# Pair-interaction tower in raw Bass: operand source of the embedding hi/lo split, transpose-bank release, and product ring depth

A Trainium2 kernel in raw Bass, reviewed for correctness before it was run.

## The reference

~~~python
import numpy as np
import jax
import jax.numpy as jnp
def _softmax(x, axis=-1):
    return jax.nn.softmax(x, axis=axis)
def _gelu(x):
    return jax.nn.gelu(x, approximate=True)
def _silu(x):
    return jax.nn.silu(x)
def _sigmoid(x):
    return jax.nn.sigmoid(x)
def _layernorm(x, axis=-1, eps=1e-05):
    m = jnp.mean(x, axis=axis, keepdims=True)
    v = jnp.var(x, axis=axis, keepdims=True)
    return (x - m) / jnp.sqrt(v + eps)
def _scatter_add(tgt, idx, src, axis=0):
    return tgt.at[idx].add(src)
def _segment_sum(src, seg, n):
    return jax.ops.segment_sum(src, seg, n)
kernel_name = 'mk_dlrm_tower_d1_rec_r8_edc466'
def setup_inputs(seed: int=0):
    np.random.seed(seed)
    _w = jnp.asarray
    def _rec_inputs():
        import jax
        import jax.numpy as jnp
        _tk = jax.random.key(seed)
        dense_ctx = jax.random.normal(jax.random.fold_in(_tk, 190), (2048, 16), jnp.float32)
        ids = jnp.stack([jax.random.randint(jax.random.fold_in(_tk, 200 + f), (2048,), 0, v, jnp.int32) for f, v in enumerate([12500, 1000, 12500, 1250, 1250, 12500, 12500, 12500, 1250, 1000, 12500, 12500, 1000, 1250, 125000, 12500, 12500, 1250, 12500, 1250, 1000, 125000, 1000, 12500, 1250, 1000, 12500, 1000, 1250, 12500, 12500, 12500])], axis=1)
        tbl_0 = 0.05 * jax.random.normal(jax.random.fold_in(_tk, 500 + 0), (12500, 64), jnp.float32)
        tbl_1 = 0.05 * jax.random.normal(jax.random.fold_in(_tk, 500 + 1), (1000, 64), jnp.float32)
        tbl_2 = 0.05 * jax.random.normal(jax.random.fold_in(_tk, 500 + 2), (12500, 64), jnp.float32)
        tbl_3 = 0.05 * jax.random.normal(jax.random.fold_in(_tk, 500 + 3), (1250, 64), jnp.float32)
        tbl_4 = 0.05 * jax.random.normal(jax.random.fold_in(_tk, 500 + 4), (1250, 64), jnp.float32)
        tbl_5 = 0.05 * jax.random.normal(jax.random.fold_in(_tk, 500 + 5), (12500, 64), jnp.float32)
        tbl_6 = 0.05 * jax.random.normal(jax.random.fold_in(_tk, 500 + 6), (12500, 64), jnp.float32)
        tbl_7 = 0.05 * jax.random.normal(jax.random.fold_in(_tk, 500 + 7), (12500, 64), jnp.float32)
        tbl_8 = 0.05 * jax.random.normal(jax.random.fold_in(_tk, 500 + 8), (1250, 64), jnp.float32)
        tbl_9 = 0.05 * jax.random.normal(jax.random.fold_in(_tk, 500 + 9), (1000, 64), jnp.float32)
        tbl_10 = 0.05 * jax.random.normal(jax.random.fold_in(_tk, 500 + 10), (12500, 64), jnp.float32)
        tbl_11 = 0.05 * jax.random.normal(jax.random.fold_in(_tk, 500 + 11), (12500, 64), jnp.float32)
        tbl_12 = 0.05 * jax.random.normal(jax.random.fold_in(_tk, 500 + 12), (1000, 64), jnp.float32)
        tbl_13 = 0.05 * jax.random.normal(jax.random.fold_in(_tk, 500 + 13), (1250, 64), jnp.float32)
        tbl_14 = 0.05 * jax.random.normal(jax.random.fold_in(_tk, 500 + 14), (125000, 64), jnp.float32)
        tbl_15 = 0.05 * jax.random.normal(jax.random.fold_in(_tk, 500 + 15), (12500, 64), jnp.float32)
        tbl_16 = 0.05 * jax.random.normal(jax.random.fold_in(_tk, 500 + 16), (12500, 64), jnp.float32)
        tbl_17 = 0.05 * jax.random.normal(jax.random.fold_in(_tk, 500 + 17), (1250, 64), jnp.float32)
        tbl_18 = 0.05 * jax.random.normal(jax.random.fold_in(_tk, 500 + 18), (12500, 64), jnp.float32)
        tbl_19 = 0.05 * jax.random.normal(jax.random.fold_in(_tk, 500 + 19), (1250, 64), jnp.float32)
        tbl_20 = 0.05 * jax.random.normal(jax.random.fold_in(_tk, 500 + 20), (1000, 64), jnp.float32)
        tbl_21 = 0.05 * jax.random.normal(jax.random.fold_in(_tk, 500 + 21), (125000, 64), jnp.float32)
        tbl_22 = 0.05 * jax.random.normal(jax.random.fold_in(_tk, 500 + 22), (1000, 64), jnp.float32)
        tbl_23 = 0.05 * jax.random.normal(jax.random.fold_in(_tk, 500 + 23), (12500, 64), jnp.float32)
        tbl_24 = 0.05 * jax.random.normal(jax.random.fold_in(_tk, 500 + 24), (1250, 64), jnp.float32)
        tbl_25 = 0.05 * jax.random.normal(jax.random.fold_in(_tk, 500 + 25), (1000, 64), jnp.float32)
        tbl_26 = 0.05 * jax.random.normal(jax.random.fold_in(_tk, 500 + 26), (12500, 64), jnp.float32)
        tbl_27 = 0.05 * jax.random.normal(jax.random.fold_in(_tk, 500 + 27), (1000, 64), jnp.float32)
        tbl_28 = 0.05 * jax.random.normal(jax.random.fold_in(_tk, 500 + 28), (1250, 64), jnp.float32)
        tbl_29 = 0.05 * jax.random.normal(jax.random.fold_in(_tk, 500 + 29), (12500, 64), jnp.float32)
        tbl_30 = 0.05 * jax.random.normal(jax.random.fold_in(_tk, 500 + 30), (12500, 64), jnp.float32)
        tbl_31 = 0.05 * jax.random.normal(jax.random.fold_in(_tk, 500 + 31), (12500, 64), jnp.float32)
        _rk = jax.random.fold_in(_tk, 7)
        W_top1 = 0.0606339 * jax.random.normal(jax.random.fold_in(_tk, 801), (272, 512), jnp.float32)
        W_top2 = 0.0441942 * jax.random.normal(jax.random.fold_in(_tk, 802), (512, 256), jnp.float32)
        W_top3 = 0.0625 * jax.random.normal(jax.random.fold_in(_tk, 803), (256, 1), jnp.float32)
        b_top1 = jnp.zeros((512,), jnp.float32)
        b_top2 = jnp.zeros((256,), jnp.float32)
        return (dense_ctx, ids, tbl_0, tbl_1, tbl_2, tbl_3, tbl_4, tbl_5, tbl_6, tbl_7, tbl_8, tbl_9, tbl_10, tbl_11, tbl_12, tbl_13, tbl_14, tbl_15, tbl_16, tbl_17, tbl_18, tbl_19, tbl_20, tbl_21, tbl_22, tbl_23, tbl_24, tbl_25, tbl_26, tbl_27, tbl_28, tbl_29, tbl_30, tbl_31, W_top1, b_top1, W_top2, b_top2, W_top3)
    dense_ctx, ids, tbl_0, tbl_1, tbl_2, tbl_3, tbl_4, tbl_5, tbl_6, tbl_7, tbl_8, tbl_9, tbl_10, tbl_11, tbl_12, tbl_13, tbl_14, tbl_15, tbl_16, tbl_17, tbl_18, tbl_19, tbl_20, tbl_21, tbl_22, tbl_23, tbl_24, tbl_25, tbl_26, tbl_27, tbl_28, tbl_29, tbl_30, tbl_31, W_top1, b_top1, W_top2, b_top2, W_top3 = _rec_inputs()
    def _L0_rec_setup():
        import jax, jax.numpy as jnp
        import numpy as np
        EMB_DIM = 64
        NUM_FIELDS = 32
        NUM_PAIRS = NUM_FIELDS * (NUM_FIELDS - 1) // 2
        D1 = 256
        BATCH = 256
        key = jax.random.key(seed)
        k1, k2, k3 = jax.random.split(key, 3)
        feat_emb = jax.random.normal(k1, (BATCH, NUM_FIELDS, EMB_DIM), dtype=jnp.float32)
        lim_k = float(np.sqrt(6.0 / (EMB_DIM + EMB_DIM)))
        kernel = jax.random.uniform(k2, (EMB_DIM, NUM_PAIRS, EMB_DIM), minval=-lim_k, maxval=lim_k, dtype=jnp.float32)
        lim_w = float(np.sqrt(6.0 / (NUM_PAIRS + D1)))
        W = jax.random.uniform(k3, (D1, NUM_PAIRS), minval=-lim_w, maxval=lim_w, dtype=jnp.float32)
        b = jnp.zeros((D1,), dtype=jnp.float32)
        return {'feat_emb': feat_emb, 'kernel': kernel, 'W': W, 'b': b}
    _L0_rec_all = _L0_rec_setup()
    _L0_rec_in = {k: v for k, v in _L0_rec_all.items() if k in ('kernel', 'W', 'b')}
    del _L0_rec_all
    return {'dense_ctx': dense_ctx, 'ids': ids, 'tbl_0': tbl_0, 'tbl_1': tbl_1, 'tbl_2': tbl_2, 'tbl_3': tbl_3, 'tbl_4': tbl_4, 'tbl_5': tbl_5, 'tbl_6': tbl_6, 'tbl_7': tbl_7, 'tbl_8': tbl_8, 'tbl_9': tbl_9, 'tbl_10': tbl_10, 'tbl_11': tbl_11, 'tbl_12': tbl_12, 'tbl_13': tbl_13, 'tbl_14': tbl_14, 'tbl_15': tbl_15, 'tbl_16': tbl_16, 'tbl_17': tbl_17, 'tbl_18': tbl_18, 'tbl_19': tbl_19, 'tbl_20': tbl_20, 'tbl_21': tbl_21, 'tbl_22': tbl_22, 'tbl_23': tbl_23, 'tbl_24': tbl_24, 'tbl_25': tbl_25, 'tbl_26': tbl_26, 'tbl_27': tbl_27, 'tbl_28': tbl_28, 'tbl_29': tbl_29, 'tbl_30': tbl_30, 'tbl_31': tbl_31, 'W_top1': W_top1, 'b_top1': b_top1, 'W_top2': W_top2, 'b_top2': b_top2, 'W_top3': W_top3, 'L0_rec_kernel': _L0_rec_in['kernel'], 'L0_rec_W': _L0_rec_in['W'], 'L0_rec_b': _L0_rec_in['b']}
def reference(dense_ctx, ids, tbl_0, tbl_1, tbl_2, tbl_3, tbl_4, tbl_5, tbl_6, tbl_7, tbl_8, tbl_9, tbl_10, tbl_11, tbl_12, tbl_13, tbl_14, tbl_15, tbl_16, tbl_17, tbl_18, tbl_19, tbl_20, tbl_21, tbl_22, tbl_23, tbl_24, tbl_25, tbl_26, tbl_27, tbl_28, tbl_29, tbl_30, tbl_31, W_top1, b_top1, W_top2, b_top2, W_top3, L0_rec_kernel, L0_rec_W, L0_rec_b):
    import jax
    import jax.numpy as jnp
    def _L0_rec_ref(feat_emb, kernel, W, b):
        import jax, jax.numpy as jnp
        import numpy as np
        EMB_DIM = 64
        NUM_FIELDS = 32
        NUM_PAIRS = NUM_FIELDS * (NUM_FIELDS - 1) // 2
        D1 = 256
        BATCH = 256
        num_fields = feat_emb.shape[1]
        rows, cols = np.triu_indices(num_fields, k=1)
        p = feat_emb[:, rows, :]
        q = feat_emb[:, cols, :]
        pij = jnp.einsum('bpe,dpe,bpd->bp', p, kernel, q)
        return pij @ W.T + b
    e = jnp.stack([tbl_0[ids[:, 0]], tbl_1[ids[:, 1]], tbl_2[ids[:, 2]], tbl_3[ids[:, 3]], tbl_4[ids[:, 4]], tbl_5[ids[:, 5]], tbl_6[ids[:, 6]], tbl_7[ids[:, 7]], tbl_8[ids[:, 8]], tbl_9[ids[:, 9]], tbl_10[ids[:, 10]], tbl_11[ids[:, 11]], tbl_12[ids[:, 12]], tbl_13[ids[:, 13]], tbl_14[ids[:, 14]], tbl_15[ids[:, 15]], tbl_16[ids[:, 16]], tbl_17[ids[:, 17]], tbl_18[ids[:, 18]], tbl_19[ids[:, 19]], tbl_20[ids[:, 20]], tbl_21[ids[:, 21]], tbl_22[ids[:, 22]], tbl_23[ids[:, 23]], tbl_24[ids[:, 24]], tbl_25[ids[:, 25]], tbl_26[ids[:, 26]], tbl_27[ids[:, 27]], tbl_28[ids[:, 28]], tbl_29[ids[:, 29]], tbl_30[ids[:, 30]], tbl_31[ids[:, 31]]], axis=1)
    z = _L0_rec_ref(e, L0_rec_kernel, L0_rec_W, L0_rec_b)
    z = z.reshape(z.shape[0], -1)
    h = jnp.concatenate([z, dense_ctx], axis=1)
    h = jnp.maximum(h @ W_top1 + b_top1, 0.0)
    h = jnp.maximum(h @ W_top2 + b_top2, 0.0)
    y = h @ W_top3
    return y
_drawn_inputs = setup_inputs
def setup_inputs(seed=0):
    import zlib
    import numpy as np
    out = dict(_drawn_inputs(seed))
    spreads = {'b_top1': (0.0, 0.1), 'b_top2': (0.0, 0.1), 'L0_rec_b': (0.0, 0.1)}
    factors = {'tbl_0': 3.315,
     'tbl_1': 3.028,
     'tbl_2': 3.277,
     'tbl_3': 3.129,
     'tbl_4': 3.495,
     'tbl_5': 3.306,
     'tbl_6': 3.106,
     'tbl_7': 3.179,
     'tbl_8': 3.274,
     'tbl_9': 2.909,
     'tbl_10': 3.265,
     'tbl_11': 3.041,
     'tbl_12': 3.141,
     'tbl_13': 3.235,
     'tbl_14': 3.106,
     'tbl_15': 3.204,
     'tbl_16': 3.382,
     'tbl_17': 3.158,
     'tbl_18': 3.296,
     'tbl_19': 2.921,
     'tbl_20': 3.072,
     'tbl_21': 3.363,
     'tbl_22': 3.569,
     'tbl_23': 2.911,
     'tbl_24': 3.365,
     'tbl_25': 2.944,
     'tbl_26': 3.168,
     'tbl_27': 3.373,
     'tbl_28': 3.32,
     'tbl_29': 3.346,
     'tbl_30': 3.191,
     'tbl_31': 3.218}
    for name, (base, spread) in spreads.items():
        noise = np.random.default_rng([zlib.crc32(name.encode()), seed]).standard_normal(out[name].shape)
        drawn = base * np.exp(spread * noise) if base else spread * noise
        out[name] = jnp.asarray(drawn.astype(out[name].dtype))
    for name, factor in factors.items():
        out[name] = (out[name] * factor).astype(out[name].dtype)
    return out
~~~

## The kernel before

This version failed with a data race:

~~~text
PsumBankConflict: PSUM bank conflict (core 0): DVE READ(transposed) and the earlier Activation READ(transposed) both use PSUM bank 4, partitions 0-31, and nothing orders them: the earlier instruction is Activation instruction #13 and engine DVE is only synchronized with Activation instructions through #12. Two engines may not access one 2048-byte PSUM bank within the same 32-partition quadrant at the same time, reads included and whether or not their bytes overlap (here partitions 0-127 on Activation and 0-127 on DVE): the bank is one single-ported RAM per partition and the hardware does not arbitrate. On trn2 the NEFF runs to completion and NRT reports TRAINIUM_NC_ERROR_TYPE_PSUM_COLLISION (NRT_EXEC_COMPLETED_WITH_ERR, code 1004), a colliding read can return corrupted data and a colliding Activation or DVE write is mostly dropped; measured for every pairing of a PE write, an Activation read or write and a DVE read or write in one block, clean across quadrants and across banks. Order the two with a semaphore wait, or put them on different banks. (neuron-cc's scheduler fences such pairs, in a pass concourse does not run; Tile serializes the accesses to each PSUM bank.)
Prior Instruction I-1294 : ACT Activation out=[dt.float32@emb_t_set:[[8192, 128], [1, 512]]] in=[dt.float32@transposed_set:[[1024, 128], [1, 512]], 0, 1, 0] func=ActivationFunctionType.Copy  update:S[s_emb_t]++1
[cut]
~~~

~~~python
from contextlib import ExitStack
import concourse.bass as bass
from concourse import mybir
NUM_FIELDS = 32
EMB = 64
BATCH = 2048
NUM_PAIRS = NUM_FIELDS * (NUM_FIELDS - 1) // 2
DENSE = 16
D1 = 256
H1 = 512
H2 = 256
P = 128
CHUNK = 512
NCHUNKS = BATCH // CHUNK
TILES = CHUNK // P
NDOUBLES = NUM_FIELDS // 2
BLOCKS = [(c, j) for c in range(1, NUM_FIELDS) for j in range((c + 1) // 2)]
NBLOCKS = len(BLOCKS)
NQUADS = NBLOCKS // 4
GROUP = 64
NGROUPS = NBLOCKS // GROUP
GROUP_QUADS = GROUP // 4
FIRST_BLOCK = {c: next(n for n, b in enumerate(BLOCKS) if b[0] == c) for c in range(1, NUM_FIELDS)}
LAST_BLOCK = {c: max(n for n, b in enumerate(BLOCKS) if b[0] == c) for c in range(1, NUM_FIELDS)}
PIECE = 1024
PIECE_BLOCKS = PIECE // P
PIECES = NBLOCKS // PIECE_BLOCKS
K_SLOTS = 4
RAW_SLOTS = 3
M_SLOTS = 8
X_SLOTS = 3
T_BANKS = 4
TP_BANKS = 2
SUM_BANKS = 2
LEAD = 4
LAYER_TERMS = [NGROUPS] * 2 + [3] * 4 + [4] * 2 + [2]
NOUTS = len(LAYER_TERMS)
Z_OUTS, H1_OUTS, H2_OUTS = 2, 6, 8
def single(c, j):
    return 2 * j + 1 == c
def slot_pairs():
    def pair(r, c):
        return r * NUM_FIELDS - r * (r + 1) // 2 + c - r - 1
    slots = [0] * (2 * NBLOCKS)
    for n, (c, j) in enumerate(BLOCKS):
        at = (n // 64) * P + (n % 4) * 32 + 2 * ((n // 4) % 16)
        slots[at] = pair(2 * j, c)
        slots[at + 1] = slots[at] if single(c, j) else pair(2 * j + 1, c)
    return slots
def block_pairs():
    def pair(r, c):
        return r * NUM_FIELDS - r * (r + 1) // 2 + c - r - 1
    out = []
    for c, j in BLOCKS:
        out += [pair(2 * j, c), pair(2 * j if single(c, j) else 2 * j + 1, c)]
    return out
def prod_slot(n):
    return n // 4 % X_SLOTS
LAYER_PHASES = [(0, 1, 2), (3, 4, 5, 6), (7, 8)]
def layer_phase(k):
    return next(g for g, outs in enumerate(LAYER_PHASES) if k in outs)
def layer_bank(k):
    return (layer_phase(k) + 1) % SUM_BANKS
def turn_steps():
    tail = FIRST_BLOCK[NUM_FIELDS - 1]
    early = {tail + 1: [("transpose", 0)], tail + 3: [("split", 0)], tail + 5: [("transpose", 1)],
             tail + 7: [("split", 1)], tail + 9: [("transpose", 2)], tail + 11: [("split", 2)]}
    ahead = {0: [("transpose", 3), ("split", 3)]}
    for j in range(4, NDOUBLES):
        n = FIRST_BLOCK[2 * j - LEAD]
        ahead.setdefault(n, []).append(("transpose", j))
        ahead.setdefault(n + 2, []).append(("split", j))
    terms = {}
    for g, outs in enumerate(LAYER_PHASES):
        quad = g * GROUP_QUADS + 2
        for k in outs:
            for term in range(LAYER_TERMS[k]):
                terms[quad] = (k, term)
                quad += 1
    steps = []
    for back, blocks in ((1, range(tail, NBLOCKS)), (0, range(tail))):
        for n in blocks:
            for kind, j in (early if back else ahead).get(n, []):
                steps.append((kind, 0, j))
            steps.append(("block", back, n))
            if n % 4 == 3:
                quad = n // 4
                steps.append(("sum", back, quad - 1) if quad else ("sum", 1, NQUADS - 1))
                if not back and quad in terms:
                    steps.append(("layer", 1, terms[quad]))
    return steps
def first_turn_steps():
    steps = [("piece", 0, p) for p in range(K_SLOTS - 1)]
    p = K_SLOTS - 1
    for kind, back, n in turn_steps():
        if back:
            continue
        if kind == "block" and p < PIECES and n == (p - K_SLOTS + 1) * PIECE_BLOCKS + 2:
            steps.append(("piece", 0, p))
            p += 1
        steps.append((kind, back, n))
    while p < PIECES:
        steps.append(("piece", 0, p))
        p += 1
    return steps
def last_turn_steps():
    return [step for step in turn_steps() if step[1]]
def run_turns(engine, turn):
    turn(0, first_turn_steps())
    with engine.Fori(1, NCHUNKS) as i:
        turn(i, turn_steps())
    turn(NCHUNKS, last_turn_steps())
def wait(engine, semaphore, count):
    if not (isinstance(count, int) and count <= 0):
        engine.wait_ge(semaphore, count)
def build(nc, tables, ids, dense_t, kernel_blocks, w_slots, l0_b, w_top1, b_top1, w_top2, b_top2, w_top3, out):
    fp32 = mybir.dt.float32
    fp32r = mybir.dt.float32r
    i32 = mybir.dt.int32
    u32 = mybir.dt.uint32
    ALU = mybir.AluOpType
    ACT = mybir.ActivationFunctionType
    split_kernel = nc.dram_tensor("split_kernel", (PIECES, P, PIECE), fp32, kind="Internal").ap()
    with ExitStack() as ctx:
        def sb(name, shape, dt=fp32):
            return ctx.enter_context(nc.sbuf_tensor(name, shape, dt))
        def psum(name, shape):
            return ctx.enter_context(nc.psum_tensor(name, shape, fp32))
        def sem(name):
            return ctx.enter_context(nc.semaphore(name))
        k_ring = sb("k_ring", [P, K_SLOTS, PIECE], fp32r)
        k_raw = sb("k_raw", [EMB, RAW_SLOTS, PIECE])
        emb = sb("emb", [P, NDOUBLES, TILES, 2, EMB])
        emb_t = sb("emb_t", [P, NDOUBLES, CHUNK])
        parts = sb("parts", [P, TP_BANKS, 2, CHUNK], fp32r)
        mov = sb("mov", [P, M_SLOTS, 2, CHUNK], fp32r)
        prod = sb("prod", [P, X_SLOTS, 4, CHUNK])
        ids_sb = sb("ids_sb", [P, BATCH // P, NUM_FIELDS], i32)
        ids_now = sb("ids_now", [P, TILES, NUM_FIELDS], i32)
        ident = sb("ident", [P, P])
        pair_sel = sb("pair_sel", [P, 62])
        w_slots_sb = sb("w_slots_sb", [P, NGROUPS, D1])
        w1_sb = sb("w1_sb", [P, 2, H1])
        w1_dense_sb = sb("w1_dense_sb", [DENSE, H1])
        w2_sb = sb("w2_sb", [P, H1 // P, H2])
        w3_sb = sb("w3_sb", [P, H2 // P])
        l0_b_sb = sb("l0_b_sb", [P, D1 // P])
        b1_sb = sb("b1_sb", [P, H1 // P])
        b2_sb = sb("b2_sb", [P, H2 // P])
        dense_sb = sb("dense_sb", [DENSE, CHUNK])
        sums_sb = sb("sums_sb", [P, NGROUPS, CHUNK])
        h1_sb = sb("h1_sb", [P, H1 // P, CHUNK])
        zh2_sb = sb("zh2_sb", [P, 2, CHUNK])
        y_sb = sb("y_sb", [1, BATCH])
        bilinear = psum("bilinear", [P, T_BANKS, CHUNK])
        transposed = psum("transposed", [P, TP_BANKS, CHUNK])
        sums = psum("sums", [P, SUM_BANKS, CHUNK])
        s_ids = sem("s_ids")
        s_weights = sem("s_weights")
        s_consts = sem("s_consts")
        s_ident = sem("s_ident")
        s_ids_now = sem("s_ids_now")
        s_raw = [sem(f"s_raw{n}") for n in range(RAW_SLOTS)]
        s_k_hi = sem("s_k_hi")
        s_k_lo = sem("s_k_lo")
        s_k_stored = [sem(f"s_k_stored{n}") for n in range(K_SLOTS)]
        s_k_loaded = [sem(f"s_k_loaded{n}") for n in range(K_SLOTS)]
        s_gathered = [sem(f"s_gathered{f}") for f in range(NUM_FIELDS)]
        s_emb_open = sem("s_emb_open")
        s_transposed = sem("s_transposed")
        s_emb_t = sem("s_emb_t")
        s_hi = sem("s_hi")
        s_lo = sem("s_lo")
        s_mov = sem("s_mov")
        s_bilinear = sem("s_bilinear")
        s_prod = sem("s_prod")
        s_summed = sem("s_summed")
        s_sums_out = sem("s_sums_out")
        s_dense = sem("s_dense")
        s_layer = sem("s_layer")
        s_layer_out = sem("s_layer_out")
        s_stored = sem("s_stored")
        NMOV = NUM_FIELDS - 1
        block = ctx.enter_context(nc.Block())
        @block.sync
        def _(sp):
            sp.dma_start(ids_sb[:], ids.rearrange("(t p) f -> p t f", p=P)).then_inc(s_ids, 16)
            for p in range(PIECES + RAW_SLOTS):
                if p < PIECES:
                    wait(sp, s_k_lo, p - RAW_SLOTS + 1)
                    sp.dma_start(k_raw[:, p % RAW_SLOTS, :],
                                 kernel_blocks[:, p * PIECE:(p + 1) * PIECE]).then_inc(s_raw[p % RAW_SLOTS], 16)
                q = p - RAW_SLOTS
                if q >= 0:
                    sp.wait_ge(s_k_lo, q + 1)
                    sp.dma_start(split_kernel[q], k_ring[:, q % K_SLOTS, :].bitcast(fp32)).then_inc(
                        s_k_stored[q % K_SLOTS], 16)
            sp.dma_start(dense_sb[:], dense_t[:, 0:CHUNK]).then_inc(s_dense, 16)
            with sp.Fori(1, NCHUNKS) as i:
                for p in range(PIECES):
                    sp.wait_ge(s_bilinear, i * NBLOCKS + PIECE_BLOCKS * (p - K_SLOTS + 1))
                    sp.wait_ge(s_k_stored[p % K_SLOTS], 16 * (PIECES // K_SLOTS))
                    sp.dma_start(k_ring[:, p % K_SLOTS, :].bitcast(fp32), split_kernel[p]).then_inc(
                        s_k_loaded[p % K_SLOTS], 16)
                sp.wait_ge(s_layer, (i - 1) * NOUTS + H1_OUTS)
                sp.dma_start(dense_sb[:], dense_t[:, bass.ds(i * CHUNK, CHUNK)]).then_inc(s_dense, 16)
            sp.wait_ge(s_layer_out, NCHUNKS * NOUTS)
            sp.dma_start(out, y_sb[:]).then_inc(s_stored, 16)
            sp.wait_ge(s_stored, 16)
        @block.gpsimd
        def _(pool):
            pool.wait_ge(s_consts, 1)
            nc.gpsimd.affine_select(out=ident[:], in_=ident[:], compare_op=ALU.not_equal, fill=1.0,
                                    base=0, pattern=[[-1, P]], channel_multiplier=1).then_inc(s_ident, 1)
            pool.wait_ge(s_ids, 16)
            def gather_chunk(i):
                for f in range(NUM_FIELDS):
                    wait(pool, s_gathered[f], i * (16 * TILES))
                nc.gpsimd.tensor_copy(ids_now[:], ids_sb[:, bass.ds(i * TILES, TILES), :]).then_inc(s_ids_now, 1)
                pool.wait_ge(s_ids_now, i + 1)
                for f in range(NUM_FIELDS):
                    if f % 2 == 0:
                        wait(pool, s_transposed, (i - 1) * NDOUBLES + f // 2 + 1)
                        pool.sem_inc(s_emb_open, 1)
                    for t in range(TILES):
                        nc.gpsimd.indirect_dma_start(
                            emb[:, f // 2, t, f % 2, :], None, tables[f],
                            bass.IndirectOffsetOnAxis(ap=ids_now[:, t, f:f + 1].bitcast(u32), axis=0),
                        ).then_inc(s_gathered[f], 16)
            gather_chunk(0)
            with pool.Fori(1, NCHUNKS) as i:
                gather_chunk(i)
        @block.scalar
        def _(act):
            weights = (
                (w_slots_sb[:], w_slots.rearrange("(g p) n -> p g n", p=P)),
                (w1_sb[:], w_top1[0:D1, :].rearrange("(g p) n -> p g n", p=P)),
                (w1_dense_sb[:], w_top1[D1:D1 + DENSE, :]),
                (w2_sb[:], w_top2.rearrange("(g p) n -> p g n", p=P)),
                (w3_sb[:], w_top3),
                (l0_b_sb[:], l0_b),
                (b1_sb[:], b_top1),
                (b2_sb[:], b_top2),
            )
            for dst, src in weights:
                act.dma_start(dst, src).then_inc(s_weights, 16)
            act.wait_ge(s_weights, 16 * len(weights))
            def split_piece(p):
                slot = p % K_SLOTS
                act.wait_ge(s_raw[p % RAW_SLOTS], 16 * (p // RAW_SLOTS + 1))
                wait(act, s_bilinear, PIECE_BLOCKS * (p - K_SLOTS + 1))
                wait(act, s_k_stored[slot], 16 * (p // K_SLOTS))
                nc.scalar.activation(k_ring[0:EMB, slot, :], k_raw[:, p % RAW_SLOTS, :],
                                     ACT.Copy).then_inc(s_k_hi, 1)
            def transposed_out(i, j):
                bank = j % TP_BANKS
                act.wait_ge(s_transposed, i * NDOUBLES + j + 1)
                wait(act, s_mov, i * NMOV + 2 * (j - TP_BANKS) + 1)
                nc.scalar.activation(parts[:, bank, 0, :], transposed[:, bank, :], ACT.Copy).then_inc(s_hi, 1)
                wait(act, s_prod, (i - 1) * NBLOCKS + FIRST_BLOCK[NUM_FIELDS - 1] + j + 1)
                nc.scalar.activation(emb_t[:, j, :], transposed[:, bank, :], ACT.Copy).then_inc(s_emb_t, 1)
            def spread(i, j):
                bank = j % TP_BANKS
                act.wait_ge(s_hi, i * NDOUBLES + j + 1)
                act.wait_ge(s_lo, i * NDOUBLES + j + 1)
                for f in (2 * j, 2 * j + 1):
                    if f == 0:
                        continue
                    if f > M_SLOTS:
                        act.wait_ge(s_bilinear, i * NBLOCKS + LAST_BLOCK[f - M_SLOTS] + 1)
                    else:
                        old = f - M_SLOTS + NUM_FIELDS
                        wait(act, s_bilinear, (i - 1) * NBLOCKS + LAST_BLOCK.get(old, -1) + 1)
                    half = slice((f % 2) * EMB, (f % 2 + 1) * EMB)
                    nc.scalar.activation(mov[0:EMB, f % M_SLOTS, :, :], parts[half, bank, :, :].bitcast(fp32),
                                         ACT.Copy)
                    nc.scalar.activation(mov[EMB:P, f % M_SLOTS, :, :], parts[half, bank, :, :].bitcast(fp32),
                                         ACT.Copy).then_inc(s_mov, 1)
            def group_out(i, g):
                act.wait_ge(s_summed, i * NQUADS + GROUP_QUADS * (g + 1))
                if g == 0:
                    wait(act, s_layer, (i - 1) * NOUTS + Z_OUTS)
                nc.scalar.activation(sums_sb[:, g, :], sums[:, g % SUM_BANKS, :], ACT.Copy).then_inc(s_sums_out, 1)
            def layer_out(i, k):
                act.wait_ge(s_layer, i * NOUTS + k + 1)
                source = sums[:, layer_bank(k), :]
                if k < Z_OUTS:
                    nc.scalar.activation(zh2_sb[:, k, :], source, ACT.Identity,
                                         bias=l0_b_sb[:, k:k + 1]).then_inc(s_layer_out, 1)
                elif k < H1_OUTS:
                    m = k - Z_OUTS
                    nc.scalar.activation(h1_sb[:, m, :], source, ACT.Relu,
                                         bias=b1_sb[:, m:m + 1]).then_inc(s_layer_out, 1)
                elif k < H2_OUTS:
                    m = k - H1_OUTS
                    nc.scalar.activation(zh2_sb[:, m, :], source, ACT.Relu,
                                         bias=b2_sb[:, m:m + 1]).then_inc(s_layer_out, 1)
                else:
                    nc.scalar.activation(y_sb[:, bass.ds(i * CHUNK, CHUNK)], source[0:1, :],
                                         ACT.Copy).then_inc(s_layer_out, 1)
            def turn(now, steps):
                for kind, back, n in steps:
                    i = now - back
                    if kind == "piece":
                        split_piece(n)
                    elif kind == "transpose":
                        transposed_out(i, n)
                    elif kind == "split":
                        spread(i, n)
                    elif kind == "sum" and (n + 1) % GROUP_QUADS == 0:
                        group_out(i, n // GROUP_QUADS)
                    elif kind == "layer" and n[1] == LAYER_TERMS[n[0]] - 1:
                        layer_out(i, n[0])
            run_turns(act, turn)
        @block.vector
        def _(dve):
            nc.vector.memset(ident[:], 0.0).then_inc(s_consts, 1)
            nc.vector.memset(pair_sel[:], 0.0).then_inc(s_consts, 1)
            dve.wait_ge(s_consts, 2)
            nc.vector.memset(pair_sel[0:EMB, 30:31], 1.0).then_inc(s_consts, 1)
            nc.vector.memset(pair_sel[EMB:P, 31:32], 1.0).then_inc(s_consts, 1)
            def split_piece(p):
                slot = p % K_SLOTS
                dve.wait_ge(s_k_hi, p + 1)
                nc.vector.tensor_tensor(k_ring[EMB:P, slot, :], k_raw[:, p % RAW_SLOTS, :],
                                        k_ring[0:EMB, slot, :].bitcast(fp32), ALU.subtract).then_inc(s_k_lo, 1)
            def split_double(i, j):
                bank = j % TP_BANKS
                dve.wait_ge(s_hi, i * NDOUBLES + j + 1)
                nc.vector.tensor_tensor(parts[:, bank, 1, :], transposed[:, bank, :],
                                        parts[:, bank, 0, :].bitcast(fp32), ALU.subtract).then_inc(s_lo, 1)
            def multiply(i, n):
                c, j = BLOCKS[n]
                if n == FIRST_BLOCK[c]:
                    dve.wait_ge(s_emb_t, i * NDOUBLES + c // 2 + 1)
                if n % 4 == 0:
                    wait(dve, s_summed, i * NQUADS + n // 4 - X_SLOTS + 1)
                dve.wait_ge(s_bilinear, i * NBLOCKS + n + 1)
                nc.vector.tensor_tensor(prod[:, prod_slot(n), n % 4, :], bilinear[:, n % T_BANKS, :],
                                        emb_t[:, j, :], ALU.mult).then_inc(s_prod, 1)
            def turn(now, steps):
                for kind, back, n in steps:
                    i = now - back
                    if kind == "piece":
                        split_piece(n)
                    elif kind == "split":
                        split_double(i, n)
                    elif kind == "block":
                        multiply(i, n)
            run_turns(dve, turn)
        @block.tensor
        def _(pe):
            pe.wait_ge(s_consts, 4)
            pe.wait_ge(s_ident, 1)
            pe.wait_ge(s_weights, 16 * 8)
            def transpose_double(i, j):
                pe.wait_ge(s_gathered[2 * j], (i + 1) * (16 * TILES))
                pe.wait_ge(s_gathered[2 * j + 1], (i + 1) * (16 * TILES))
                wait(pe, s_emb_t, i * NDOUBLES + j - TP_BANKS + 1)
                wait(pe, s_lo, i * NDOUBLES + j - TP_BANKS + 1)
                for t in range(TILES):
                    last = nc.tensor.transpose(transposed[:, j % TP_BANKS, t * P:(t + 1) * P],
                                               emb[:, j, t, :, :], ident[:])
                last.then_inc(s_transposed, 1)
            def bilinear_block(now, i, n):
                c, j = BLOCKS[n]
                piece = n // PIECE_BLOCKS
                slot = piece % K_SLOTS
                if n % PIECE_BLOCKS == 0 or n == FIRST_BLOCK[NUM_FIELDS - 1]:
                    if isinstance(i, int) and i == 0:
                        pe.wait_ge(s_k_lo, piece + 1)
                    else:
                        pe.wait_ge(s_k_loaded[slot], ((i - 1) * (PIECES // K_SLOTS) + piece // K_SLOTS + 1) * 16)
                if n == FIRST_BLOCK[c]:
                    pe.wait_ge(s_mov, i * NMOV + c)
                wait(pe, s_prod, i * NBLOCKS + n - T_BANKS + 1)
                col = n % PIECE_BLOCKS * P
                for part in range(2):
                    last = nc.tensor.matmul(bilinear[:, n % T_BANKS, :], k_ring[:, slot, col:col + P],
                                            mov[:, c % M_SLOTS, part, :], start=part == 0, stop=part == 1)
                last.then_inc(s_bilinear, 1)
            def sum_quad(i, quad):
                g, pos = divmod(quad, GROUP_QUADS)
                if pos == 0:
                    wait(pe, s_sums_out, i * NGROUPS + g - SUM_BANKS + 1)
                    outs = sum(layer_phase(k) < g for k in range(NOUTS))
                    wait(pe, s_layer_out, (i - 1) * NOUTS + outs)
                pe.wait_ge(s_prod, i * NBLOCKS + 4 * quad + 4)
                for b in sorted(range(4), key=lambda b: single(*BLOCKS[4 * quad + b])):
                    rows = EMB if single(*BLOCKS[4 * quad + b]) else P
                    last = nc.tensor.matmul(sums[32 * b:32 * b + 32, g % SUM_BANKS, :],
                                            pair_sel[0:rows, 30 - 2 * pos:62 - 2 * pos],
                                            prod[0:rows, prod_slot(4 * quad), b, :],
                                            start=pos == 0, stop=pos == GROUP_QUADS - 1,
                                            tile_position=(0, 32 * b))
                last.then_inc(s_summed, 1)
            def layer(i, k, term):
                last_term = term == LAYER_TERMS[k] - 1
                if term == 0:
                    pe.wait_ge(s_sums_out, (i + 1) * NGROUPS + layer_phase(k))
                    if k:
                        pe.wait_ge(s_layer_out, i * NOUTS + k)
                if k < Z_OUTS:
                    weights, x = w_slots_sb[:, term, k * P:(k + 1) * P], sums_sb[:, term, :]
                elif k < H1_OUTS:
                    cols = slice((k - Z_OUTS) * P, (k - Z_OUTS + 1) * P)
                    if term == 0:
                        pe.wait_ge(s_dense, (i + 1) * 16)
                        weights, x = w1_dense_sb[:, cols], dense_sb[:]
                    else:
                        weights, x = w1_sb[:, term - 1, cols], zh2_sb[:, term - 1, :]
                elif k < H2_OUTS:
                    weights, x = w2_sb[:, term, (k - H1_OUTS) * P:(k - H1_OUTS + 1) * P], h1_sb[:, term, :]
                else:
                    weights, x = w3_sb[:, term:term + 1], zh2_sb[:, term, :]
                last = nc.tensor.matmul(sums[0:weights.shape[1], layer_bank(k), :], weights, x,
                                        start=term == 0, stop=last_term)
                if last_term:
                    last.then_inc(s_layer, 1)
            def turn(now, steps):
                for kind, back, n in steps:
                    i = now - back
                    if kind == "transpose":
                        transpose_double(i, n)
                    elif kind == "block":
                        bilinear_block(now, i, n)
                    elif kind == "sum":
                        sum_quad(i, n)
                    elif kind == "layer":
                        layer(i, *n)
            run_turns(pe, turn)
def kernel(**inputs):
    import numpy as np
    import concourse.bacc as bacc
    from concourse.bass_utils import run_bass_kernel_spmd
    nc = bacc.Bacc("TRN2", target_bir_lowering=False, num_devices=1)
    arrays = {}
    def give(name, a):
        a = np.ascontiguousarray(a)
        arrays[name] = a
        return nc.dram_tensor(name, a.shape, mybir.dt.from_np(a.dtype), kind="ExternalInput").ap()
    def columns(v):
        return np.asarray(v).reshape(-1, P).T
    tables = [give(f"table_{f}", inputs[f"tbl_{f}"]) for f in range(NUM_FIELDS)]
    ids = give("ids", inputs["ids"])
    dense_t = give("dense_t", np.asarray(inputs["dense_ctx"]).T)
    k = np.asarray(inputs["L0_rec_kernel"])
    kernel_blocks = give("kernel_blocks", k[:, block_pairs(), :].reshape(EMB, NBLOCKS * P))
    w_slots = give("w_slots", np.asarray(inputs["L0_rec_W"]).T[slot_pairs()])
    l0_b = give("l0_b", columns(inputs["L0_rec_b"]))
    w_top1 = give("w_top1", inputs["W_top1"])
    b_top1 = give("b_top1", columns(inputs["b_top1"]))
    w_top2 = give("w_top2", inputs["W_top2"])
    b_top2 = give("b_top2", columns(inputs["b_top2"]))
    w_top3 = give("w_top3", columns(inputs["W_top3"]))
    out = nc.dram_tensor("out", (1, BATCH), mybir.dt.float32, kind="ExternalOutput").ap()
    build(nc, tables, ids, dense_t, kernel_blocks, w_slots, l0_b, w_top1, b_top1, w_top2, b_top2, w_top3, out)
    r = run_bass_kernel_spmd(nc, [arrays], core_ids=[0])
    return np.asarray(r.results[0]["out"]).reshape(BATCH, 1)
~~~

## The change

The change removes the Vector engine's read of the transpose PSUM banks. The low part of each transposed embedding pair is now formed from the SBUF copy `emb_t`, so only the Scalar engine evacuates `transposed`, and TensorE needs only `s_emb_t` before it reuses a bank. The product ring goes from three slots to two, so that its slot numbering divides the 64 quads of a chunk and stays in step from one chunk to the next.

~~~diff
--- before.py
+++ after.py
@@ -27,9 +27,9 @@
 PIECES = NBLOCKS // PIECE_BLOCKS
 K_SLOTS = 4
 RAW_SLOTS = 3
 M_SLOTS = 8
-X_SLOTS = 3
+X_SLOTS = 2
 T_BANKS = 4
 TP_BANKS = 2
 SUM_BANKS = 2
 LEAD = 4
@@ -326,9 +326,10 @@
                                         k_ring[0:EMB, slot, :].bitcast(fp32), ALU.subtract).then_inc(s_k_lo, 1)
             def split_double(i, j):
                 bank = j % TP_BANKS
                 dve.wait_ge(s_hi, i * NDOUBLES + j + 1)
-                nc.vector.tensor_tensor(parts[:, bank, 1, :], transposed[:, bank, :],
+                dve.wait_ge(s_emb_t, i * NDOUBLES + j + 1)
+                nc.vector.tensor_tensor(parts[:, bank, 1, :], emb_t[:, j, :],
                                         parts[:, bank, 0, :].bitcast(fp32), ALU.subtract).then_inc(s_lo, 1)
             def multiply(i, n):
                 c, j = BLOCKS[n]
                 if n == FIRST_BLOCK[c]:
@@ -356,9 +357,8 @@
             def transpose_double(i, j):
                 pe.wait_ge(s_gathered[2 * j], (i + 1) * (16 * TILES))
                 pe.wait_ge(s_gathered[2 * j + 1], (i + 1) * (16 * TILES))
                 wait(pe, s_emb_t, i * NDOUBLES + j - TP_BANKS + 1)
-                wait(pe, s_lo, i * NDOUBLES + j - TP_BANKS + 1)
                 for t in range(TILES):
                     last = nc.tensor.transpose(transposed[:, j % TP_BANKS, t * P:(t + 1) * P],
                                                emb[:, j, t, :, :], ident[:])
                 last.then_inc(s_transposed, 1)
~~~

## The check

The check is the build for the chip, then a run in the instruction-level simulator with its race detector on. The run must end, and the outputs must be finite and agree with the reference within bounds. The ways it can end:

A. it passes
B. a data race: two accesses to the same memory (SBUF, PSUM or DRAM) that nothing orders, a PSUM bank conflict among them
C. a semaphore race: a wait that different increments can meet, or an increment or clear that is not ordered with a wait and can change what the wait sees
D. deadlock or hang: instructions wait on each other for ever, whether the build finds the cycle, the simulator stops, or the run times out
E. NaN or inf turns up in an output or on the way
F. wrong values: finite, but they differ from the reference by more than the check allows
G. a read of memory that was never written or still holds another tile's data, or an access out of bounds
H. the build refuses the kernel: no space, an operand or instruction that the hardware rules do not allow, or a check of the builder such as low-precision accumulation
I. the chip stops the program with an error

## The review, before the run

**The edited split.** ACT writes `parts[:, bank, 0, :]` and then `emb_t[:, j, :]`. DVE waits for `s_hi` and for `s_emb_t >= i * NDOUBLES + j + 1` before reading both, so both reads are ordered. DVE no longer touches `transposed`, so the reported ACT/DVE bank conflict is gone. `emb_t` is an fp32 copy, so the subtraction is numerically unchanged.

**Transpose banks.** PE waits for `s_emb_t` of double j-2. That is ACT's last read of the bank and follows the hi copy in ACT order. Dropping `s_lo` is sound. At j=0 the count is 16i-1, which covers double 14 of the previous chunk.

**Reuse of `emb_t` and `parts`.**
- ACT overwrites `emb_t[:, j]` after `s_prod` reaches (i-1)·256+240+j+1. That covers both the last multiply and the earlier split read on DVE.
- The `s_mov` count at j=0 is 31i-3, one short of field 29. PE waited for all 31 at block 240 before the transpose, so `s_transposed` carries the order.

**Product ring.** NBLOCKS is 256 and NQUADS is 64. With three slots, quad 63 and the next chunk's quad 0 shared slot 0 under a wait of only 64i-2. With two slots, quad 0 waits for 64i-1 and reuses the slot of quad 62. PE sums quad q-2 after block 4q-1, before DVE needs the slot for block 4q. This is safe and does not block.

**Kernel pieces.**
- Tail pieces 30 and 31 of chunk 0 run with a register `i`, so their `s_k_loaded` wait is for 0.
- `s_prod >= 237` at block 240 follows DVE's `split_piece(31)`, issued before block 226, so they are ordered.
- Reloads wait for the slot's last bilinear block and for all 128 store increments. Each slot gets 384 load increments and the last wait asks for 384.

**Moving ring.** Field 8 has the weak wait (i-1)·256, but field 7's earlier wait on ACT already asked for 256i. Safe.

**Gathers, raw loads, dense.** Each wait asks for the full sum of the DMAs in flight, and the next issue follows the consumer. Safe.

**Sums banks.** Group g uses bank g%2, and layer phase p uses bank (p+1)%2. `sum_quad` at pos 0 waits for group g-2 and for layers of phases below g. This orders the banks in steady state. Each quadrant's accumulation opens with `start=pos == 0`.

**Layer waits, every turn.** `layer` at term 0 executes `pe.wait_ge(s_sums_out, (i + 1) * NGROUPS + layer_phase(k))`. The extra `layer_phase(k)` is there because the next chunk's groups 0 and 1 use the bank that phase 1 or 2 is about to take.

`s_sums_out` rises only in `group_out`, at quads 15, 31, 47 and 63:
- turn 0: 3 increments;
- turns 1 to 3: 4 each;
- turn 4: 1, for quad 63 of chunk 3;
- total: 16.

`last_turn_steps` keeps every step with `back` equal to 1, so it includes all layers of chunk 3, with i = 4-1 = 3. Layers 0 to 2 are phase 0 and ask for 16, which is met. Layer 3 is phase 1 and asks for 17. Layers 7 and 8 would ask for 18.

No chunk 4 exists to raise the count, so PE stops at layer 3. ACT then waits in `layer_out(3, 3)` for `s_layer >= 31`, where only 30 arrive. SP waits for `s_layer_out >= 36`, where only 30 arrive. The output store never starts. The previous version stopped at ACT instruction 13 and never got this far.

**Other checks.** DVE input start partitions match. SBUF use shrinks. All 128 sums partitions are written before they are read. Nothing points to a build refusal or an unwritten read.

**Least trusted place:** the `s_sums_out` wait in `layer` during the final turn. A race would have to appear earlier in the run to displace the hang, and the orders above close those found.

A 2%, B 5%, C 2%, D 87%, E 0.5%, F 1%, G 1%, H 1%, I 0.5%

Forecast: D

## The result

The version deadlocked.

~~~text
DeadlockException: Deadlock detected!
simulate(): machine quiescent with 11 timeline(s) still parked — deadlock:
  core 0 I-2041: parked on SemWait { wait: SyncWait { sync_type: semaphore, id: 161, ant_name: Some("s_layer"), wait_mode: sem_ge_imm, wait_value: Some(31), wait_reg: None }, receive_overhead_ns: 8 }
  core 0 I-2043: parked on DeviceAcquire { device: Engine { engine: Activation, component: WAIT_STAGE }, role: OTHER, parts: DeviceParts { mask: 65535, mode: 0 } }
  core 0 I-2045: parked on DeviceAcquire { device: Engine { engine: Activation, component: WAIT_STAGE }, role: OTHER, parts: DeviceParts { mask: 65535, mode: 0 } }
  core 0 I-2047: parked on DeviceAcquire { device: Engine { engine: Activation, component: WAIT_STAGE }, role: OTHER, parts: DeviceParts { mask: 65535, mode: 0 } }
  core 0 I-2049: parked on DeviceAcquire { device: Engine { engine: Activation, component: WAIT_STAGE }, role: OTHER, parts: DeviceParts { mask: 65535, mode: 0 } }
  core 0 I-2051: parked on DeviceAcquire { device: Engine { engine: Activation, component: WAIT_STAGE }, role: OTHER, parts: DeviceParts { mask: 65535, mode: 0 } }
  core 0 I-359: parked on SemWait { wait: SyncWait { sync_type: semaphore, id: 162, ant_name: Some("s_layer_out"), wait_mode: sem_ge_imm, wait_value: Some(36), wait_reg: None }, receive_overhead_ns: 0 }
  core 0 I-7426: parked on SemWait { wait: SyncWait { sync_type: semaphore, id: 159, ant_name: Some("s_sums_out"), wait_mode: sem_ge_imm, wait_value: Some(17), wait_reg: None }, receive_overhead_ns: 12 }
  core 0 I-7460: parked on DeviceAcquire { device: Engine { engine: Activation, component: WAIT_STAGE }, role: OTHER, parts: DeviceParts { mask: 65535, mode: 0 } }
  core 0 I-7468: parked on SemWait { wait: SyncWait { sync_type: semaphore, id: 97, ant_name: Some("barrier_Pool_Activation_PE_DVE_SP_release"), wait_mode: sem_ge_imm, wait_value: Some(1), wait_reg: None }, receive_overhead_ns: 11 }
  core 0 I-7472: parked on SemWait { wait: SyncWait { sync_type: semaphore, id: 96, ant_name: Some("barrier_Pool_Activation_PE_DVE_SP_gather"), wait_mode: sem_ge_imm, wait_value: Some(4), wait_reg: None }, receive_overhead_ns: 8 }
  The program has branches, so an instruction said to be still to come may never run.
  Core 0: PE is stuck at I-7426 (EventSemaphore, just before kernel.py:416): s_sums_out (Sem159) is 16 and must be >= 17. Everything found on this core that adds to it has run; ACT I-2033 (Activation, kernel.py:283) is the last in program order.
[cut]
~~~

## The repair

A later version passed the same check. Against the failing version:

~~~diff
--- before.py
+++ after.py
@@ -397,7 +397,8 @@
             def layer(i, k, term):
                 last_term = term == LAYER_TERMS[k] - 1
                 if term == 0:
-                    pe.wait_ge(s_sums_out, (i + 1) * NGROUPS + layer_phase(k))
+                    meanwhile = 0 if isinstance(i, int) else layer_phase(k)
+                    pe.wait_ge(s_sums_out, (i + 1) * NGROUPS + meanwhile)
                     if k:
                         pe.wait_ge(s_layer_out, i * NOUTS + k)
                 if k < Z_OUTS:
~~~

## Why

**Cause.** The fault is one line in `layer`, which the change did not touch: `pe.wait_ge(s_sums_out, (i + 1) * NGROUPS + layer_phase(k))`. In a looped turn the layers belong to the previous chunk, while the current chunk's groups share the two `sums` banks. Phase 1 uses bank 0, which the current chunk's group 0 has just held. Phase 2 uses bank 1, which its group 1 has held. The added `layer_phase(k)` waits for those groups to be copied out. In the last turn there is no current chunk, but the line still adds the phase.

**Arithmetic.** `s_sums_out` rises only in `group_out`, at quads 15, 31, 47 and 63.
- Turn 0 keeps only the steps with `back` equal to 0, which gives 3.
- Turns 1 to 3 give 4 each.
- The last turn has quad 63 of chunk 3 only, which gives 1.

The total is 16. In the last turn `i = now - back` is 4 - 1 = 3. Layers 0 to 2 are phase 0 and ask for 16. Layer 3 is phase 1 and asks for 4 * 4 + 1 = 17.

**Order in the last turn.**
- **ACT** runs `group_out` for group 3, then `layer_out` for layers 0, 1 and 2. It next waits in `layer_out(3, 3)` for `s_layer` at 3 * 9 + 3 + 1 = 31.
- **PE** finishes layers 0 to 2, bringing `s_layer` to 27 + 3 = 30. It then meets the wait for 17, which stands ahead of layer 3's matmuls, and those carry the 31st increment.
- **SP** stands after its loop at `sp.wait_ge(s_layer_out, NCHUNKS * NOUTS)`, which is 36.

So SP waits for ACT, ACT waits for PE, and PE waits for an increment that no instruction holds. It is a shortage and not a cycle. The tool agrees: "s_sums_out (Sem159) is 16 and must be >= 17", and "Everything found on this core that adds to it has run". It also prints the waits for 31 and 36. The `WAIT_STAGE` entries are Activation instructions behind the parked one, and the barrier entries are secondary.

**Why only now.** The earlier version has the same line, but it stopped on the PSUM conflict with Activation instruction #13. With the change, the run went on to the last turn.

**The repair.** `meanwhile = 0 if isinstance(i, int) else layer_phase(k)` drops the extra count where `i` is a Python int. Turn 0 has no layer steps and the looped turns have a register `i`, so this selects exactly the last turn. There the wait becomes 16.

This is a cure. Bank 0 last held group 2 of chunk 3, whose copy-out is the 15th increment, and no later group refills it. Later layers are ordered among themselves by `s_layer_out`. In the looped turns the stricter count stays, so the protection remains where it is needed. Every line of the repair belongs to the fault, and the version with it passed the check.

**Not settled.** The edits to `X_SLOTS`, `split_double` and `transpose_double` play no part in the hang. No run shows them one at a time. In the old version, three product slots put quad 63 and the next quad 0 in the same slot under a wait of 64i-2. That looks like a second hazard, but no run shown reaches it. The message, as cut here, does not show the values of `s_layer` and `s_layer_out`; 30 comes from counting.

## On a chip

It would hang on a chip too: PE would wait for a 17th increment that no instruction makes, and the store of `y_sb` would never be issued. This rests on the code's counts and on the Trainium skill's "Debugging Trainium Hangs", which names unsatisfiable semaphore waits as a cause of kernel hangs; no chip run is shown.

## The review in hindsight

The review was right in both letter and mechanism. The deciding step was to leave the edited lines and count `s_sums_out` over every turn: "total: 16", set against "Layer 3 is phase 1 and asks for 17." It also checked that `last_turn_steps` keeps the layer steps. It gave the reason for the extra count, and then "No chunk 4 exists to raise the count", so the line could be seen as correct in the loop and wrong after it.

The numbers it derived for the other waiters, 31 on `s_layer` and 36 on `s_layer_out`, are the ones the tool printed. It also noted that the earlier version had stopped too soon to show the hang, so it did not take the absence of an earlier deadlock as evidence.

Most race candidates were closed with a count or an order; the gathers, raw loads and dense load were only summed up. Nothing shown contradicts those closings: the repaired version passed with these lines unchanged. No flaw bears on the forecast.

## What to carry to other kernels

When a software pipeline is peeled into first, looped and last turns, total each semaphore's increments over all turns and compare that total with the largest value any wait asks for in the peeled last turn. A wait that counts work of the next trip may be right inside the loop, and cannot be met after it when no next trip makes those increments. When a change removes an early failure, recount the code behind it as well, because the run that failed early did not reach those lines.
